# A change to a kernel

A Trainium2 kernel in raw Bass. Each change is traced through the code before it is run; then its result is given, and at the end why.

## The inputs

From the reference program:

~~~python
kernel_name = 'mk_gnn_preln_d2_gnn_r8_2c0e8a'
~~~

The reference program's inputs, by name, type and shape:

~~~text
x: float32 [3750, 256]
src: int32 [63750]
dst: int32 [63750]
edge_type_8: int32 [63750]
L0_gnn_conv_weights: float32 [8, 4, 256, 64]
L0_gnn_attn_l: float32 [8, 4, 64]
L0_gnn_attn_r: float32 [8, 4, 64]
L0_gnn_h_bias: float32 [256]
L1_gnn_W_in: float32 [256, 256]
L1_gnn_b_in: float32 [256]
L1_gnn_W_agg: float32 [3, 256, 256]
L1_gnn_W_self: float32 [3, 256, 256]
L1_gnn_b_hid: float32 [3, 256]
L1_gnn_W_out: float32 [256, 256]
L1_gnn_b_out: float32 [256]
~~~

## The kernel

This version passes the check below. Parts that the changes do not touch are left out, as marked.

~~~python
import concourse.bass as bass
from concourse import mybir
from collections import namedtuple
from contextlib import ExitStack, nullcontext
FP32 = mybir.dt.float32
BF16 = mybir.dt.bfloat16
F16 = mybir.dt.float16
I16 = mybir.dt.int16
I32 = mybir.dt.int32
ALU = mybir.AluOpType
ACT = mybir.ActivationFunctionType
AX = mybir.AxisListType
P = 128
N, E, F, R, H, D = 3750, 63750, 256, 8, 4, 64
# ... lines 15 to 22 left out
U, G = 12, 3
QT = 4
NQT = U // QT
UH = U * H
TB = U * G
# ... lines 28 to 33 left out
NS = T // U
PADSRC = NBLK * P
FE = F + H
RW = FE
# ... lines 38 to 40 left out
WK, CQ = 16, 512
NQ = P // WK
NREAL = -(-N // WK)
# ... lines 44 to 61 left out
class Chain:
    def __init__(self, eng, sem, before=0):
        self.eng, self.sem, self.before, self.n = eng, sem, before, 0
    def link(self, ins):
        ins.then_inc(self.sem, 1)
        self.n += 1
        self.eng.wait_ge(self.sem, self.before + self.n)
def gnn_kernel(nc, x, src, dst, etype, conv_w, attn_l, attn_r, h_bias, w_in, b_in, w_agg, w_self,
               b_hid, w_out, b_out, out):
    ctx = ExitStack()
    with ctx:
# ... lines 73 to 81 left out
        def sem(name):
            names[name] = names.get(name, 0) + 1
            s = nc.alloc_semaphore(f"{name}_{names[name]}")
            phase_sems.append(s)
            return s
# ... lines 87 to 113 left out
        PS = ctx.enter_context(nc.psum_tensor("PS", [P, 8, 512], FP32))
# ... lines 115 to 121 left out
        nodebase, nodeid, dsel = sb("nodebase", [P, NS]), sb("nodeid", [P, NS]), sb("dsel", [P, NS])
# ... lines 123 to 125 left out
        iota_w = sb("iota_w", [P, P])
# ... lines 127 to 169 left out
        built = Build(*[nc.alloc_semaphore(a) for a in ("pair_free", "pair_ready", "window_evicted")])
# ... lines 171 to 175 left out
        def shift_codes(dve, b):
            first, many = FIRST_W[b], BLOCK_W[b]
            dve.wait_ge(s_cl[b % 4], loaded(b))
            dve.wait_ge(built.pair, first * DEPTH + 1)
# ... lines 180 to 183 left out
        def window_dve(dve, w, k):
            dve.wait_ge(built.free, w * DEPTH + DEPTH)
            for j in range(DEPTH):
                s = (w * DEPTH + j) % RING
                dve.tensor_scalar(code[:, s, :], iota_c[:, 0:P], rel[:, k, j:j + 1], None, ALU.is_equal)
                dve.tensor_scalar(other[:, s, :], iota_c[:, :], pairs_in[:, w, j, 1:2], None, ALU.is_equal
                                  ).then_inc(built.pair, 1)
        def window_pe(pe, w):
            wait_past(pe, built.evicted, w + 1 - len(BBS))
            for j in range(DEPTH):
                s = (w * DEPTH + j) % RING
                pe.wait_ge(built.pair, w * DEPTH + (j + 2))
                pe.matmul(PS[:, BBS[w % len(BBS)], :], code[:, s, :], other[:, s, :], start=(j == 0), stop=(j == DEPTH - 1)
                          ).then_inc(built.free, 1)
        def window_act(act, w):
            act.wait_ge(built.free, w * DEPTH + (DEPTH + RING))
            wait_past(act, s_stored[w % KEPT_W], w // KEPT_W * 16)
            act.activation(counts[:, w % KEPT_W, :], PS[:, BBS[w % len(BBS)], :], ACT.Copy).then_inc(built.evicted, 1)
        def window_sp(sp, w):
            sp.wait_ge(built.evicted, w + 1)
# ... lines 204 to 219 left out
        s_io, s_c = sem("iotas"), sem("consts")
# ... lines 221 to 230 left out
        s_pad, s_rl, s_cv = sem("pads_set"), sem("rows_loaded"), sem("rows_converted")
        s_tail = sem("tails_set")
# ... lines 233 to 293 left out
        def tile_ends(flag=None):
            s_fc, s_tp, s_br = sem("ends_picked"), sem("ends_turned"), sem("ends_rowed")
# ... lines 296 to 317 left out
        s_k, s_ks = sem("check_steps"), sem("check_sum")
# ... lines 319 to 356 left out
        def sort_edges(flag, key_array, other_array):
# ... lines 358 to 367 left out
            s_z, s_l, s_e, s_a, s_pk, s_pp, s_pi, s_cp, s_is, s_sd, s_rl, s_rd = [sem(a) for a in (
# ... lines 369 to 372 left out
            with nc.Block() as block:
                @block.sync
                def _(sp):
                    with when(sp, flag):
# ... lines 377 to 384 left out
                        rows = rec_tab.rearrange("(t j) a -> t (j a)", j=P)
# ... lines 386 to 412 left out
                def _(dve):
                    with when(dve, flag):
# ... lines 415 to 458 left out
                        def pick(i, first=False):
                            for s in range(4):
                                if not first:
                                    dve.wait_ge(s_sc[s], i * 16)
                                dve.tensor_copy(idx4[:, s:s + 1], pos_i[:, bass.ds(i * 4 + s, 1)]).then_inc(s_cp, 1)
# ... lines 464 to 483 left out
        def tile_tables(c0, c1, flag=None):
            nc_ = c1 - c0
            cut_at = (c1 - c0) * P
            s_f, s_tt, s_te, s_mk, s_ms, s_bb, s_pa = (
                sem("rows_made"), sem("rows_turned"), sem("tiles_made"), sem("masks_made"), sem("masks_stored"),
                sem("base_spread"), sem("pairs_packed"))
# ... lines 490 to 493 left out
            with nc.Block() as block:
                @block.vector
                def _(dve):
                    with when(dve, flag):
# ... lines 498 to 516 left out
                        for i, to in enumerate((typ_t, dstloc, fidx_i, code_t, col_t)):
# ... lines 518 to 523 left out
                            while at < c1 * P:
# ... lines 525 to 534 left out
                                e.link(dve.tensor_tensor(
                                    to[:, at:end].rearrange("p (s u) -> p s u", s=many),
                                    got[:, at - c0 * P:end - c0 * P].rearrange("p (s u) -> p s u", s=many),
                                    nodebase[:, sub:sub + many].unsqueeze(2).to_broadcast(
# ... lines 539 to 552 left out
                def _(pool):
                    with when(pool, flag):
# ... lines 555 to 557 left out
                        c.link(pool.tensor_scalar(k, cut(key), BIG, None, ALU.mult))
                        c.link(pool.memset(m[:, :, 0, 0:1], 0.0))
                        c.link(pool.tensor_tensor(m[:, :, 0, 1:P], k[:, :, 0:P - 1], k[:, :, 1:P], ALU.subtract))
                        c.link(pool.tensor_tensor(m[:, :, 1, :], k[:, :, 0:1].to_broadcast([P, nc_, P]), k, ALU.subtract))
                        c.link(pool.tensor_tensor(m[:, :, 2, :], k, k[:, :, P - 1:P].to_broadcast([P, nc_, P]),
# ... lines 563 to 586 left out
        s_w, s_wc, s_ws, s_ri, s_rw, s_xz = (sem("window_steps"), sem("windows_counted"), sem("window_sums"),
                                             sem("row_masks"), sem("row_masks_stored"), sem("x_zeroed"))
# ... lines 589 to 601 left out
        with nc.Block() as block:
            @block.vector
            def _(dve):
                dve.memset(x_all[:, NBLK - 1:32, :], 0.0).then_inc(s_xz, 1)
                c = Chain(dve, s_w)
                starts = win_f[:, 0:NTW].unsqueeze(1).to_broadcast([P, CT, NTW])
                first = small[:, 51:51 + CT]
                c.link(dve.tensor_scalar(ends, key[:, :, GRAIN - 1:P:GRAIN], float(NQ), None, ALU.mult))
                for g in range(PARTS_T):
                    c.link(dve.tensor_tensor(ended[:, g, :, :], ends[:, :, g:g + 1].to_broadcast([P, CT, NTW]), starts,
                                             ALU.is_lt))
                c.link(dve.tensor_scalar(first, key[:, :, 0], float(NQ), -float(P), ALU.mult, ALU.add))
                c.link(dve.tensor_tensor(begun, first.unsqueeze(2).to_broadcast([P, CT, NTW]), starts, ALU.is_lt))
# ... lines 615 to 618 left out
                while at < T - DUP:
                    size = min(512, T - DUP - at)
                    c.link(dve.tensor_tensor(same_t[:, 0:size], base_r[0:1, at + DUP:at + DUP + size],
                                             base_r[0:1, at:at + size], ALU.is_equal))
# ... lines 623 to 629 left out
                c.link(dve.scalar_tensor_tensor(small[0:1, 29:30], small[0:1, 30:31], small[0:1, 26:27],
                                                small[0:1, 29:30], ALU.mult, ALU.add))
# ... lines 632 to 636 left out
                c.link(dve.tensor_scalar(edge0, PS[0:1, 7, 0:NTW], float(GRAIN), None, ALU.mult))
                c.link(dve.tensor_scalar(small[0:1, 35:36], small[0:1, 27:28], float(P), None, ALU.mult))
# ... lines 639 to 655 left out
                c.link(dve.tensor_scalar(small[0:1, 36:36 + NC - 1], iota_w[0:1, 1:NC], float(CW), None, ALU.mult))
                c.link(dve.tensor_tensor(
                    below, row.unsqueeze(1).to_broadcast([1, NC - 1, spots]),
                    small[0:1, 36:36 + NC - 1].unsqueeze(2).to_broadcast([1, NC - 1, spots]), ALU.is_lt))
# ... lines 660 to 681 left out
            def _(pool):
# ... lines 683 to 688 left out
                c.link(pool.tensor_scalar(csx[:, :, 1:U + 1], csx[:, :, 1:U + 1], BIG, None, ALU.mult))
                c.link(pool.memset(csx[:, :, 0:1], -BIG))
                c.link(pool.tensor_tensor(cbx[:, :, 0:U - 1], base3[:, :, 0:U - 1], base3[:, :, 1:U], ALU.subtract))
                c.link(pool.tensor_scalar(cbx[:, :, 0:U - 1], cbx[:, :, 0:U - 1], BIG, None, ALU.mult))
# ... lines 693 to 696 left out
                c.link(pool.tensor_scalar(cnx, cnx, BIG, None, ALU.mult))
            @block.sync
            def _(sp):
# ... lines 700 to 704 left out
                for buf, v in ((hb_b, h_bias), (bout_b, b_out)):
                    sp.dma_start(buf[:, :], v.rearrange("(o n) -> o n", o=1).to_broadcast([P, F])).then_inc(s_ld, 16)
# ... lines 707 to 712 left out
                for a, n in ((csx, U + 1), (cbx, U), (cnx, U)):
                    for h in range(H):
                        sp.dma_start(rm_tab[:, at:at + n].unsqueeze(0), a).then_inc(s_rw, 16)
                        at += n
                sp.wait_ge(s_rw, 16 * 3 * H)
# ... lines 718 to 720 left out
        def ln_stats(dve, rows, c, slot, stats_done, var_ready):
            for b in range(4):
                dve.bn_stats(stats[:, slot, b, :], rows(b)).then_inc(stats_done, 1)
# ... lines 724 to 727 left out
        def ln_finish(dve, rows, c, slot, std_done, rstd_done, hn_ready, to):
# ... lines 729 to 731 left out
            for b in range(4):
                dve.tensor_scalar(to[:, b, :], rows(b), mv[:, slot, b, 0:1], rstd[:, slot, b:b + 1],
                                  ALU.subtract, ALU.mult).then_inc(hn_ready, 1)
        s_bs, s_vr, s_sd, s_rs, s_hn, s_tp, s_ht, s_el, s_ee, s_et = [sem(x) for x in (
            "stats_done", "var_ready", "std_done", "rstd_done", "hn_ready", "hn_turned", "ht_ready",
            "el_ready", "el_kept", "el_stored")]
        s_pr, s_pp = sem("products"), sem("pool_products")
        with nc.Block() as block:
            @block.vector
            def _(dve):
                def x_rows(c):
                    return lambda b: x_all[:, bass.ds(c * 4 + b, 1), :].rearrange("p o f -> p (o f)")
                def keep(c, slot):
                    dve.wait_ge(s_el, c + 1)
                    dve.tensor_scalar(elr[:, bass.ds(c * 4, 4), :, :],
                                      PS[:, 4 + slot, 0:256].rearrange("p (b i n) -> p b i n", b=4, i=2),
                                      0.0, None, ALU.add).then_inc(s_ee, 1)
                def step(c, slot, first, last):
# ... lines 750 to 753 left out
                    ln_finish(dve, x_rows(c), c, slot, s_sd, s_rs, s_hn, hN[:, slot, :, :])
# ... lines 755 to 758 left out
                for i in range(2):
                    c.link(dve.tensor_tensor(prod[0], wc[:, 0, :], attn[i], ALU.mult))
                    for k in range(K2):
                        if k == 1:
                            dve.wait_ge(s_pp, i + 1)
                        c.link(dve.tensor_reduce(wlr[:, k, i * RH:(i + 1) * RH],
                                                 prod[k].rearrange("p (c d) -> p c d", d=D), AX.X, ALU.add))
# ... lines 766 to 771 left out
            def _(pool):
                pool.wait_ge(s_at, 16 * (K2 * R + 2))
                for i in range(2):
                    if i == 1:
                        pool.wait_ge(s_pr, 3)
                    pool.tensor_tensor(prod[1], wc[:, 1, :], attn[i], ALU.mult).then_inc(s_pp, 1)
            @block.scalar
            def _(act):
# ... lines 780 to 782 left out
                def step(c, slot, first, last):
# ... lines 784 to 791 left out
                    act.activation(hT[:, :, bass.ds(c * CW, CW)], banks, ACT.Relu).then_inc(s_ht, 1)
# ... lines 793 to 819 left out
            def _(sp):
                sp.wait_ge(s_ld, 16 * 4)
                def store(c, slot, first, last):
                    blocks = min(4, NBLK + 1 - 4 * c) if isinstance(c, int) else 4
                    sp.wait_ge(s_ee, c + 1)
                    sp.dma_start(er_tab[bass.ds(c * CW, blocks * P), :].rearrange("(b p) n -> p b n", p=P),
                                 elr[:, bass.ds(c * 4, blocks), 1, :]).then_inc(s_et, 16)
# ... lines 827 to 835 left out
        ring = work[:, 0:TB * RW].rearrange("p (s f) -> p s f", s=TB)
        onehot = stg[:, 0:U * P].rearrange("p (s n) -> p s n", s=U)
        onehotT = stg[:, U * P:2 * U * P]
        dst_b = stg[:, 3072:3072 + U * P // 2].bitcast(I16)
# ... lines 840 to 842 left out
        fout = stg[:, 7936:7936 + 2 * 2 * FE].rearrange("p (s r f) -> p s r f", s=2, r=2)
# ... lines 844 to 856 left out
        tsel = sb("tsel", [P, U, R, H])
        sc = sb("sc", [P, UH])
        mk = sb("mk", [UH, MW])
        fw, bw, top, shifted = [sb(a, [UH, P]) for a in ("fw", "bw", "top", "shifted")]
        cd = sb("cd", [UH, 2])
        rm = sb("rm", [1, RM])
        cs_row, cb_row, cn_row = (rm[:, 0:H * (U + 1)], rm[:, H * (U + 1):H * (2 * U + 1)], rm[:, H * (2 * U + 1):RM])
        a_row, p_row = [sb(a, [1, H * (U + 1)]) for a in ("a_row", "p_row")]
        q_row, c_row, d_row = [sb(a, [1, UH]) for a in ("q_row", "c_row", "d_row")]
        fac_x, fac = sb("fac_x", [1, 2 * H]), sb("fac", [1, 2 * H])
# ... lines 867 to 872 stand in the diff
        EXT = FE
        (s_fm, s_fe, s_hz, s_in, s_pr) = [nc.alloc_semaphore(a) for a in (
# ... lines 875 to 886 stand in the diff
             "rows_summed", "rows_ready", "rows_stored")]
        def settle(eng, i):
            if not isinstance(i, int):
                eng.sem_inc(passed, 1)
        def num(i, j, per, plus):
            return i * (G * per) + (j * per + plus)
        def after(i, j, d):
            return i + (j + d) // G, (j + d) % G
# ... lines 895 to 899 left out
        s_xl = [sem(f"x_loaded{i}") for i in range(2)]
# ... lines 901 to 926 left out
        with nc.Block() as block:
            @block.gpsimd
            def _(pool):
# ... lines 930 to 932 left out
                def gather(s, sem_, idx):
                    pool.indirect_dma_start(
                        out=ring[:, s, 0:FE], out_offset=None, in_=feat_tab[:, :],
                        in_offset=bass.IndirectOffsetOnAxis(ap=idx, axis=0)).then_inc(sem_, 16)
                with when(pool, 3):
                    for s in range(SUBS):
                        i, j = at(s)
                        for q in range(NQT):
                            if s >= G:
                                pool.wait_ge(s_gat, num(i, j, NQT, q + 1 - (G - 1) * NQT))
                            for u in range(q * QT, (q + 1) * QT):
                                gather(j * U + u, s_ga[j * NQT + q], fidx_i[:, s * U + u:s * U + u + 1])
                with when(pool, 2):
                    n = turns_of(pool)
                    def gathers(i, j):
                        for q in range(NQT):
                            pool.wait_ge(s_ix, num(i, j, NQT, q + 1))
                            settle(pool, i)
                            for u in range(j * U + q * QT, j * U + (q + 1) * QT):
# ... lines 952 to 957 left out
            def _(act):
                act.wait_ge(s_in, 7)
                w = 0
                for b in range(NBLK):
                    for cc in range(4):
# ... lines 963 to 969 left out
                        act.activation(fout[:, slot, :, 0:F], PS[:, cc, :].rearrange("p (r f) -> p r f", r=2), ACT.Copy
                                       ).then_inc(s_fe, 1)
                        act.copy(fout[:, slot, :, F:FE],
                                 elr[:, b, 0, 2 * cc * H:(2 * cc + 2) * H].rearrange("p (r h) -> p r h", r=2)
                                 ).then_inc(s_fe, 1)
                        act.wait_ge(s_fe, 2 * q + 2)
                        act.dma_start(feat_tab[0:PADSRC * R, :].rearrange("(n r) f -> n r f", r=R)[
                            b * P:(b + 1) * P, 2 * cc:2 * cc + 2, :], fout[:, slot, :, :]).then_inc(s_fs[slot], 16)
# ... lines 978 to 983 stand in the diff
                    for u in range(half * QT // 2, (half + 1) * QT // 2):
                        s = j * U + q * QT + u
                        for h in range(H):
                            a = ring[:, s, h * D:(h + 1) * D]
                            ins = act.activation(a, a, ACT.Copy, scale=ring[:, s, F + h:F + h + 1])
                    if half:
                        ins.then_inc(s_sa, 1)
                def index(i, j, q):
                    act.wait_ge(s_gat, num(i, j, NQT, q + 1 + NQT))
                    act.sem_inc(passed, 1)
                    t = (j * NQT + q) * QT
                    act.copy(idx_ring[:, t:t + QT], fidx_i[:, bass.ds(num(i, j, U, G * U + q * QT), QT)]).then_inc(s_ix, 1)
                def keep(i, j):
                    act.wait_ge(s_grp, num(i, j, 1, 2))
                    act.wait_ge(s_hs, num(i, j, 16, 16))
                    act.activation(outs[:, j, 0:EXT], PS[:, OUTS[j], 0:EXT], ACT.Copy).then_inc(s_ev, 1)
                def step(i, j, last=False):
                    nxt = after(i, j, 1)
                    for half in range(2):
                        scale(i, j, 2, half)
# ... lines 1004 to 1006 left out
                    if not last:
                        act.wait_ge(s_rs, num(i, j, 2, 2))
                        weigh(*nxt)
                    keep(i, j)
                    if not last:
                        act.wait_ge(s_ex, num(*nxt, 1, 2))
                        for half in range(2):
                            scale(*nxt, 1, half)
# ... lines 1015 to 1039 left out
                def begin(dynamic):
                    if dynamic:
                        for q in range(G * NQT):
                            act.copy(idx_ring[:, q * QT:(q + 1) * QT], fidx_i[:, q * QT:(q + 1) * QT]).then_inc(s_ix, 1)
                    weigh(0, 0)
                    act.wait_ge(s_ex, 2)
                    for half in range(2):
                        scale(0, 0, 1, half)
                walk(act, step, part, begin)
            @block.tensor
            def _(pe):
# ... lines 1051 to 1064 left out
                def er_of(i, j):
                    pe.wait_ge(s_oT, num(i, j, 1, 1))
# ... lines 1067 to 1069 left out
                    for u in range(U):
                        mm = pe.matmul(PS[:, ERB, u * RH:(u + 1) * RH], onehotT[:, u * P:(u + 1) * P], er_win[:, :],
                                       start=True, stop=True)
                    mm.then_inc(s_er, 1)
                def turn_scores(i, j):
                    pe.wait_ge(s_c1, num(i, j, 1, 1))
                    pe.wait_ge(s_ex, num(i, j, 1, 1))
# ... lines 1077 to 1088 left out
                def turn_back(i, j):
                    pe.wait_ge(s_c4, num(i, j, 1, 1))
                    settle(pe, i)
                    pe.transpose(BACK_PS, shifted[:, :], ident[0:UH, 0:UH]).then_inc(s_bk, 1)
                def old_row(i, j):
                    pe.wait_ge(s_ev, num(i, j, 1, 3))
                    if isinstance(i, int):
                        chosen = dsel[:, i * G + j:i * G + j + 1]
                    else:
                        pe.wait_ge(s_dc, num(i, j, 1, 1))
# ... lines 1099 to 1102 left out
                def quarter_sum(i, j, q):
# ... lines 1104 to 1108 left out
                    if q == 0:
                        pe.wait_ge(s_ev, num(i, j, 1, 1))
                        settle(pe, i)
                    for u in range(QT):
                        t = q * QT + u
                        mm = pe.matmul(PS[:, OUTS[j], 0:EXT], onehot[:, t, :], ring[:, j * U + t, 0:EXT],
                                       start=(t == 0), stop=(t == U - 1), skip_group_check=True)
                    mm.then_inc(s_gat, 1)
                def step(i, j, last=False):
                    nxt, far = after(i, j, 1), ahead(i, j)
                    if not last:
                        turn_scores(*nxt)
                    quarter_sum(i, j, 0)
                    if not last:
                        turn_ends(*nxt)
                    quarter_sum(i, j, 1)
                    if not last:
                        turn_carries(*nxt)
                    old_row(i, j)
                    quarter_sum(i, j, 2)
                    pe.wait_ge(s_rs, num(i, j, 2, 2))
                    settle(pe, i)
                    pe.matmul(PS[0:1, OUTS[j], 0:EXT], ones[0:1, 0:1], carried[:, 0:EXT], start=False, stop=True,
                              skip_group_check=True).then_inc(s_grp, 1)
                    if not last:
                        turn_back(*nxt)
                    if inside(*far):
                        er_of(*far)
                def part(c):
# ... lines 1138 to 1154 left out
                    for b in range(4):
                        for k in range(K2):
                            mm = pe.matmul(BOUND[:, b // 2, (b % 2) * F:(b % 2 + 1) * F],
# ... lines 1158 to 1170 left out
                pe.wait_ge(built.evicted, NREAL)
                walk(pe, step, part, begin)
            @block.vector
            def _(dve):
                dve.memset(outs[:, :, :], 0.0).then_inc(s_in, 1)
                dve.memset(pad_row[:, 0:F], 0.0).then_inc(s_in, 1)
                dve.memset(pad_row[:, F:FE], -BIG).then_inc(s_in, 1)
# ... lines 1178 to 1181 left out
                dve.sem_inc(built.free, RING)
                dve.sem_inc(built.pair, 1)
                dve.sem_inc(s_gat, NQT)
                for s in (s_er, s_sel, s_ex, s_grp):
                    dve.sem_inc(s, 1)
                dve.sem_inc(s_ev, G)
                dve.sem_inc(s_in, 1)
                w = 0
                for b in range(NBLK):
                    many = BLOCK_W[b]
                    shift_codes(dve, b)
# ... lines 1193 to 1204 stand in the diff
                        tmask[:, :, :], typ_t[:, tiles_of(i, j, 0, U)].unsqueeze(2).to_broadcast([P, U, R]),
                        iota_w[:, 0:R].unsqueeze(1).to_broadcast([P, U, R]), ALU.is_equal))
                    dve.wait_ge(s_er, num(i, j, 1, 2))
                    c.link(dve.tensor_tensor(tsel[:, :, :, :].rearrange("p u r h -> p (u r) h"),
                                             PS[:, ERB, 0:U * RH].rearrange("p (n h) -> p n h", h=H),
                                             tmask[:, :, :].rearrange("p u r -> p (u r)").unsqueeze(2)
                                             .to_broadcast([P, U * R, H]), ALU.mult))
                    dve.tensor_reduce(by_head(er_sel[:, j, :]).rearrange("p h t -> p t h"),
                                      tsel[:, :, :, :].rearrange("p u r h -> p u h r"), AX.X, ALU.add).then_inc(s_sel, 1)
                CHAIN = 12
                def score(i, j):
                    for q in range(NQT):
                        dve.wait_ge(s_ga[j * NQT + q], i * (16 * QT) + 16 * QT)
                    dve.wait_ge(s_sel, num(i, j, 1, 2))
                    er = by_head(er_sel[:, j, :]).rearrange("p h t -> p t h")
                    c = Chain(dve, s_kc, num(i, j, CHAIN, 0))
                    c.link(dve.tensor_tensor(by_head(sc[:, :]).rearrange("p h t -> p t h"),
                                             ring[:, j * U:(j + 1) * U, F:FE], er, ALU.add))
                    dve.scalar_tensor_tensor(sc[:, :], sc[:, :], SLOPE, sc[:, :], ALU.mult, ALU.max).then_inc(s_c1, 1)
                def scan(i, j):
# ... lines 1225 to 1230 left out
                    c = Chain(dve, s_kc, num(i, j, CHAIN, 1))
                    c.link(dve.tensor_tensor(top[:, :], fw[:, :], bw[:, :], ALU.max))
                def carry(i, j, first=False):
                    heads = lambda a: a[:, :].rearrange("p (h t) -> p h t", h=H)
                    dve.wait_ge(s_r, num(i, j, 1, 1))
                    if not first:
                        dve.wait_ge(s_fx, num(i, j, 1, 0))
                    c = Chain(dve, s_kc, num(i, j, CHAIN, 2))
                    c.link(dve.tensor_copy(heads(a_row)[:, :, 1:U + 1], by_head(A_PS)))
                    c.link(dve.tensor_tensor_scan(p_row[:, :], cs_row, a_row[:, :], -BIG, ALU.add, ALU.max))
                    c.link(dve.tensor_tensor_scan(q_row[:, ::-1], cb_row[:, ::-1], F_PS[:, ::-1], -BIG, ALU.add, ALU.max))
                    c.link(dve.tensor_tensor(heads(c_row), heads(p_row)[:, :, 0:U], by_head(cn_row), ALU.add))
                    dve.tensor_tensor(heads(d_row)[:, :, 0:U - 1], heads(q_row)[:, :, 1:U], by_head(cn_row)[:, :, 1:U],
                                      ALU.add).then_inc(s_c3, 1)
                    c.link(dve.tensor_tensor(fac_x[:, H:2 * H], heads(q_row)[:, :, 0], heads(c_row)[:, :, 0], ALU.max))
                    c.link(dve.tensor_tensor(fac_x[:, 0:H], heads(c_row)[:, :, 0], fac_x[:, H:2 * H], ALU.subtract))
                    c.link(dve.tensor_copy(heads(a_row)[:, :, 0], heads(p_row)[:, :, U]))
                def bring(i, j):
                    dve.wait_ge(s_fx, num(i, j, 1, 1))
                    dve.wait_ge(s_grp, num(i, j, 1, 1))
                    dve.tensor_tensor(carried[:, 0:F].rearrange("p (h d) -> p h d", h=H),
                                      ROW_PS[:, 0:F].rearrange("p (h d) -> p h d", h=H),
                                      fac[:, 0:H].unsqueeze(2).to_broadcast([1, H, D]), ALU.mult).then_inc(s_rs, 1)
                    dve.tensor_tensor(carried[:, F:EXT], ROW_PS[:, F:EXT], fac[:, 0:H], ALU.mult).then_inc(s_rs, 1)
                def shift(i, j, now=None):
                    dve.wait_ge(s_cd, num(i, j, 1, 1))
                    if now:
                        bring(*now)
                    c = Chain(dve, s_kc, num(i, j, CHAIN, 9))
                    c.link(dve.tensor_copy(cd[:, :], CD_PS))
                    c.link(dve.scalar_tensor_tensor(top[:, :], mk[:, P:2 * P], cd[:, 0:1], top[:, :], ALU.add, ALU.max))
                    c.link(dve.scalar_tensor_tensor(top[:, :], mk[:, 2 * P:MW], cd[:, 1:2], top[:, :], ALU.add, ALU.max))
                    dve.tensor_tensor(shifted[:, :], V_PS, top[:, :], ALU.subtract).then_inc(s_c4, 1)
# ... lines 1264 to 1277 stand in the diff
                    if not isinstance(i, int):
                        dve.tensor_copy(dcol[:, j:j + 1], dsel[:, bass.ds(num(i, j, 1, 0), 1)]).then_inc(s_dc, 1)
                    if not last:
                        score(*nxt)
                    onehots(i, j, NQT - 1)
                    if not last:
                        scan(*nxt)
                    if isinstance(i, int) and inside(*then):
                        select(*then)
                    if inside(*far):
                        make_turned(*far)
                    if not last:
# ... lines 1290 to 1301 stand in the diff
                    if c == NC:
                        return
                    xc = xb[c % 2]
                    dve.wait_ge(s_xl[c % 2], 32 * (c // 2) + 32)
                    dve.wait_ge(s_hl, 16 * c + 16)
                    k = Chain(dve, s_x1, X1_STEPS * c)
                    k.link(dve.tensor_scalar(rden[:, :, :], hin[:, :, F:EXT], 0.5, None, ALU.max))
                    k.link(dve.reciprocal(rden[:, :, :], rden[:, :, :]))
                    heads = hin[:, :, 0:F].rearrange("p b (h d) -> p b h d", h=H)
                    k.link(dve.tensor_tensor(heads, heads, rden[:, :, 0:H].unsqueeze(3).to_broadcast([P, 4, H, D]), ALU.mult))
                    k.link(dve.tensor_tensor(b4(xc), b4(xc), hb_b[:, :].unsqueeze(1).to_broadcast([P, 4, F]), ALU.add))
                    k.link(dve.tensor_tensor(b4(xc), b4(xc), hin[:, :, 0:F], ALU.add))
                    rows = lambda b: b4(xc)[:, b, :]
                    ln_stats(dve, rows, c, 0, s_bs, s_vr)
                    wait_past(dve, s_t2, c)
                    ln_finish(dve, rows, c, 0, s_sd2, s_rs2, s_hn, hn)
                    dve.wait_ge(s_hn, 4 * c + 4)
                    dve.tensor_tensor(b4(xc), b4(xc), bout_b[:, :].unsqueeze(1).to_broadcast([P, 4, F]), ALU.add
                                      ).then_inc(s_xb, 1)
                def begin(dynamic):
                    for v in range(2):
                        make_turned(0, v)
                        select(0, v)
                    if not dynamic:
                        make_turned(0, 2)
# ... lines 1327 to 1336 stand in the diff
                sp.wait_ge(s_in, 7)
                sp.dma_start(feat_tab[PADSRC * R:PADSRC * R + 1, :], pad_row[:, :]).then_inc(s_pr, 16)
                def load_x(c):
                    xc = b4(xb[c % 2])
                    if c == NC - 1:
                        sp.dma_start(xc[:, 0, :], x[c * CW:c * CW + P, :]).then_inc(s_xl[c % 2], 16)
                        sp.dma_start(xc[0:LAST, 1, :], x[c * CW + P:N, :]).then_inc(s_xl[c % 2], 16)
                    else:
                        sp.dma_start(xc, x[c * CW:(c + 1) * CW, :].rearrange("(b p) f -> p b f", p=P)
                                     ).then_inc(s_xl[c % 2], 32)
                w = 0
                for b in range(NBLK):
# ... lines 1349 to 1353 left out
                    if b < NC * 3 and b % 3 == 1:
                        at_row = b // 3 * CW
                        sp.dma_start(h_tab[at_row:at_row + CW, :].rearrange("(b p) f -> p b f", p=P),
                                     outs[:, 0:1, :].to_broadcast([P, 4, RW])).then_inc(s_hz, 16)
                    if b in (24, 26):
                        load_x((b - 24) // 2)
                    if b == 28:
                        sp.dma_start(a_tab[NREAL * P:NTW * P, :].rearrange("(w p) c -> p w c", p=P),
                                     outs[:, 0:1, 0:CQ // 2].bitcast(F16).to_broadcast([P, NTW - NREAL, CQ])
                                     ).then_inc(s_hz, 16)
                sp.wait_ge(s_hz, 16 * (NC + 1))
                sp.sem_inc(s_hs, 16 * G)
# ... lines 1366 to 1368 left out
                def base_of(i, j):
                    sp.load([base_held], base_i[0:1, bass.ds(num(i, j, 1, 0), 1)])
                    return sp.snap(base_held, min_val=0, max_val=N - 1)
                def load_dst(i, j):
                    wait_past(sp, s_oT, num(i, j, 1, 0))
                    settle(sp, i)
                    sp.dma_start(dst_b, dst_tab.rearrange("(o c) p j -> o (c p j)", o=1)[
                        :, bass.ds(num(i, j, U * P, 0), U * P)].to_broadcast([P, U * P])).then_inc(s_db, 16)
                def load_er(i, j):
                    sp.wait_ge(s_er, num(i, j, 1, 1))
                    settle(sp, i)
                    sp.dma_start(er_win[:, :], er_tab[bass.ds(base_of(i, j), P), :]).then_inc(s_ew, 16)
                def load_masks(i, j):
                    wait_past(sp, s_c4, num(i, j, 1, 0))
                    settle(sp, i)
                    rows = mask_tab.rearrange("c p n -> (c p) n")
                    for h in range(H):
                        sp.dma_start(mk[h * U:(h + 1) * U, :], rows[bass.ds(num(i, j, U, 0), U), :]).then_inc(s_mk, 16)
                    sp.dma_start(rm[:, :], rm_tab[bass.ds(num(i, j, 1, 0), 1), :]).then_inc(s_mk, 16)
                def store_group(i, j):
                    sp.wait_ge(s_ev, num(i, j, 1, 4))
                    settle(sp, i)
                    sp.wait_ge(s_hs, num(i, j, 16, 16 * G))
                    settle(sp, i)
                    sp.dma_start(h_tab[bass.ds(base_of(i, j), P), :], outs[:, j, :]).then_inc(s_hs, 16)
                def load_h(c, stores):
                    sp.wait_ge(s_hs, stores)
# ... lines 1396 to 1449 left out
                with when(sp, 2):
# ... lines 1451 to 1465 left out
                    for s, per in ((s_mk, 16 * (H + 1)), (s_db, 16), (s_ew, 16)):
                        sp.wait_ge(s, n * (G * per) + 2 * per)
                        sp.sem_inc(passed, 1)
                for k in range(KEPT_W):
                    sp.wait_ge(s_stored[k], 16 * ((NREAL + KEPT_W - 1 - k) // KEPT_W))
        end_phase()
        again = Build(*[sem(a) for a in ("pair_free", "pair_ready", "window_evicted")])
        s_rt, s_as, s_rs = sem("rest_taken"), sem("counts_stored"), sem("rest_stored")
        REAL = NTW
        past_held = {}
        def pairs_of(eng, w):
            if eng.engine not in past_held:
                past_held[eng.engine] = [eng.alloc_register(f"pairs{j}") for j in range(2)]
            eng.load(past_held[eng.engine], past_i[0:1, bass.ds(w, 2)])
            return [eng.snap(eng.snap(r) & 2047, min_val=0, max_val=T + NTW) for r in past_held[eng.engine]]
        def ring_slot(buf, p):
            return buf[:, bass.ds(p & (RING - 1), 1), :].rearrange("p o n -> p (o n)")
        with nc.Block() as block:
            @block.vector
            def _(dve):
                with when(dve, 1):
                    dve.sem_inc(s_rt, 1)
                    dve.sem_inc(again.free, RING)
                    dve.sem_inc(again.evicted, 1)
                    with dve.Fori(0, REAL) as w:
                        first, upto = pairs_of(dve, w)
                        lo = dve.value_load(lo_i[0:1, bass.ds(w, 1)], min_val=0, max_val=T - 1)
                        with dve.Fori(first, upto) as p:
                            t = (p - first + lo).with_bounds(min_val=0, max_val=T - 1)
                            dve.wait_ge(again.free, p + 1)
                            dve.tensor_scalar(ring_slot(code, p), iota_c[:, 0:P], win_f[:, bass.ds(w, 1)],
                                              code_t[:, bass.ds(t, 1)], ALU.add, ALU.is_equal)
                            dve.tensor_scalar(ring_slot(other, p), iota_c[:, :], col_t[:, bass.ds(t, 1)], None,
                                              ALU.is_equal).then_inc(again.pair, 1)
                        dve.wait_ge(again.evicted, w + 2)
                        dve.wait_ge(s_rs, w * 16 + 16)
# ... lines 1502 to 1504 left out
            def _(pe):
                with when(pe, 1):
                    with pe.Fori(0, REAL) as w:
# ... lines 1508 to 1516 left out
                        pe.wait_ge(again.evicted, w + 2)
# ... lines 1518 to 1520 left out
            def _(act):
                with when(act, 1):
                    with act.Fori(0, REAL) as w:
# ... lines 1524 to 1526 left out
                        act.activation(counts[:, 0, :], PS[:, BBS[0], :], ACT.Copy).then_inc(again.evicted, 1)
            @block.sync
            def _(sp):
                with when(sp, 1):
                    sp.sem_inc(s_as, 16)
                    sp.sem_inc(s_rs, 16)
                    with sp.Fori(0, REAL) as w:
                        sp.wait_ge(again.evicted, w + 2)
                        sp.dma_start(a_tab[bass.ds(w * P, P), :], counts[:, 0, :]).then_inc(s_as, 16)
                        sp.wait_ge(s_rt, w + 2)
                        sp.dma_start(res_tab[bass.ds(w * P, P), :], counts[:, 1, :]).then_inc(s_rs, 16)
                    sp.wait_ge(s_as, REAL * 16 + 16)
                    sp.wait_ge(s_rs, REAL * 16 + 16)
# ... lines 1540 to 1546 left out
        y_sb = [kept(f"y_sb{i}", [P, NBLK, 3, F], BF16) for i in range(2)]
# ... lines 1548 to 1552 left out
        rows_in = kept("rows_in", [P, 2, KB, F])
        mean = kept("mean", [P, K2, CQ])
        left = kept("left", [P, 4, F])
# ... lines 1556 to 1561 left out
        (s_dp, s_da, s_dg, s_rg, s_rv, s_yh, s_yr, s_ym, s_y0, s_use, s_mean, s_self, s_sum, s_h, s_rows, s_hi, s_tf,
         s_mid, s_lo, s_rf, s_rl) = [sem(a) for a in (
# ... lines 1564 to 1566 left out
        s_yl = [sem(f"y0_loaded{i}") for i in range(2)]
        s_al = [sem(f"a_loaded{i}") for i in range(SLOTS)]
        s_xl = [sem(f"x1_loaded{i}") for i in range(2)]
        s_ot = [sem(f"out_stored{i}") for i in range(2)]
        with nc.Block() as block:
            @block.sync
            def _(sp):
# ... lines 1574 to 1593 left out
                for ug in range(NU):
# ... lines 1595 to 1606 left out
                    with sp.If(flag > 0):
                        with sp.Fori(0, NBLK) as kb:
# ... lines 1609 to 1612 left out
                            sp.dma_start(r_sb[:, 0:n], by_q(res_tab)[u, bass.ds(kb * P, P), 0:n]).then_inc(s_rl, 16)
# ... lines 1614 to 1646 left out
            def _(pe):
# ... lines 1648 to 1658 left out
                def rows(ug):
# ... lines 1660 to 1662 left out
                    for b in range(blocks_of[u]):
                        for k in range(K2):
                            mm = pe.matmul(PS[:, 6 + b // 2, (b % 2) * F:(b % 2 + 1) * F],
# ... lines 1666 to 1720 left out
            def _(dve):
# ... lines 1722 to 1752 left out
                for ug in range(NU):
# ... lines 1754 to 1764 left out
                    dve.tensor_tensor(mean[:, :, 0:n], SUMS(ug, n),
                                      rdeg[:, u, 0:n].unsqueeze(1).to_broadcast([P, K2, n]), ALU.mult).then_inc(s_mean, 1)
# ... lines 1767 to 1802 left out
~~~

## The check

Each version is built for the chip and then run in the instruction-level simulator with its race detector on. The run must end, and the outputs must be finite and agree with the reference within bounds. A version can fail by a data race, a semaphore race, a deadlock, NaN or inf, wrong values, a read of memory that it has not written, or a refusal by the build. The simulator fills memory that was never written with NaN and refuses most reads of bytes that still belong to an earlier tile. The race detector takes semaphore waits and drains, with what follows from them, as order. Queue order serves between TensorE's matmuls and transposes, except in the row-tile case below; on another engine it does not order a compute instruction's write after an earlier compute instruction's read, whatever the distance. It also counts as data races, when nothing orders them, two engines on one PSUM bank and 32-partition quadrant, reads included; two matmuls from different row tiles of one tiling mode into one bank and quadrant; and two Pool instructions in which different Q7 cores both read or both write the same 16 partitions, the cores being counted from each operand's start partition. A wait on an engine's compute instruction covers its earlier compute instructions. Most reads of SBUF or PSUM bytes last written under another tensor's name are refused, padding included.

## Change 1, to the kernel above

~~~diff
--- before.py
+++ after.py
@@ -867,6 +867,8 @@
         carried = sb("carried", [1, RW])
         pad_row = sb("pad_row", [1, FE])
         rden = sb("rden", [P, 4, H])
+        IOTA_PS, ONE_PS = PS[:, 4, 0:P], PS[:, 4, P:P + 1]
+        WEIGHT_PS = PS[:, 4, 2 * P:2 * P + QT * H].rearrange("p (t h) -> p t h", h=H)
         V_PS, A_PS, F_PS = PS[0:UH, CHB, 0:P], PS[0:1, CHB, 128:128 + UH], PS[0:1, CHB, 176:176 + UH]
         CD_PS, BACK_PS, ROW_PS = PS[0:UH, CHB, 224:226], PS[:, CHB, 0:UH], PS[0:1, CHB, 226:226 + FE]
         by_head = lambda a: a.rearrange("p (h t) -> p h t", h=H)
@@ -875,12 +877,13 @@
             "feat_summed", "feat_kept", "h_zeroed", "step_buffers_set", "pad_row_stored")]
         s_fs = [nc.alloc_semaphore(f"feat_stored{i}") for i in range(2)]
         (s_ix, s_gat, s_sa, s_sd, s_oh, s_db, s_ew, s_oT, s_er, s_sel, s_mk, s_c1, s_v, s_c2, s_r, s_c3, s_cd, s_c4,
-         s_bk, s_ex, s_fx, s_rs, s_grp, s_ev, s_hs, s_kc, s_kp, s_dc) = [sem(a) for a in (
+         s_bk, s_ex, s_fx, s_rs, s_grp, s_ev, s_hs, s_kc, s_kp, s_dc, s_ip) = [sem(a) for a in (
              "idx_ready", "quarter_summed", "quarters_scaled", "first_quarter_scaled", "onehots_ready", "dst_loaded",
              "er_window_loaded", "onehotT_ready", "er_ready", "er_selected", "masks_loaded", "scores_ready",
              "scores_turned", "rows_scanned", "ends_rowed", "carries_ready", "carries_turned", "shifted_ready",
              "shifted_turned", "weights_ready", "carry_factor_ready", "carried_ready", "group_summed", "group_kept",
-             "group_stored", "chain_links", "select_links", "row_chosen")]
+             "group_stored", "chain_links", "select_links", "row_chosen",
+             "psum_constants_set")]
         (s_w, s_hl, s_sx, s_x1, s_xb, s_bs, s_vr, s_sd2, s_rs2, s_hn, s_t2, s_ht, s_wi, s_h0, s_t3, s_tb, s_st) = [sem(a) for a in (
              "weights_loaded", "h_loaded", "x1_stored", "x1_steps", "x1_biased", "stats_done", "var_ready",
              "std_done", "rstd_done", "hn_ready", "hn_turned", "ht_ready", "input_layer_summed", "h0_kept",
@@ -978,6 +981,7 @@
                 def weigh(i, j):
                     tiles = ring[:, j * U:(j + 1) * U, F:FE]
                     act.wait_ge(s_bk, num(i, j, 1, 1))
+                    act.activation(WEIGHT_PS, by_head(BACK_PS)[:, :, 0:QT].rearrange("p h t -> p t h"), ACT.Exp)
                     act.activation(tiles, by_head(BACK_PS).rearrange("p h t -> p t h"), ACT.Exp).then_inc(s_ex, 1)
                     act.activation(fac[:, 0:H], fac_x[:, 0:H], ACT.Exp).then_inc(s_fx, 1)
                 def scale(i, j, q, half):
@@ -1193,12 +1197,16 @@
                     for k in range(many):
                         window_dve(dve, w + k, k)
                     w += many
+                dve.wait_ge(built.evicted, NREAL)
+                dve.tensor_copy(IOTA_PS, iota_w[:, :]).then_inc(s_ip, 1)
+                dve.memset(ONE_PS, 1.0).then_inc(s_ip, 1)
+                dve.wait_ge(s_ip, 2)
                 tiles_of = lambda i, j, q, n: bass.ds(num(i, j, U, q * QT), n)
                 def make_turned(i, j):
                     dve.wait_ge(s_db, num(i, j, 16, 16))
                     dve.wait_ge(s_er, num(i, j, 1, 1))
-                    dve.tensor_scalar(onehotT, dst_b, nodeid[:, bass.ds(num(i, j, 1, 0), 1)], None, ALU.is_equal
-                                      ).then_inc(s_oT, 1)
+                    dve.scalar_tensor_tensor(onehotT, dst_b, nodeid[:, bass.ds(num(i, j, 1, 0), 1)],
+                                             ONE_PS.to_broadcast([P, U * P]), ALU.is_equal, ALU.mult).then_inc(s_oT, 1)
                 def select(i, j):
                     c = Chain(dve, s_kp, num(i, j, 2, 0))
                     c.link(dve.tensor_tensor(
@@ -1264,14 +1272,14 @@
                 def onehots(i, j, q):
                     dve.wait_ge(s_gat, num(i, j, NQT, q + 1))
                     dve.tensor_tensor(
-                        onehot[:, q * QT:(q + 1) * QT, :], iota_w[:, :].unsqueeze(1).to_broadcast([P, QT, P]),
+                        onehot[:, q * QT:(q + 1) * QT, :], IOTA_PS.unsqueeze(1).to_broadcast([P, QT, P]),
                         dstloc[:, tiles_of(i, j, q, QT)].unsqueeze(2).to_broadcast([P, QT, P]), ALU.is_equal
                     ).then_inc(s_oh, 1)
                 def scale(i, j):
                     dve.wait_ge(s_ex, num(i, j, 1, 2))
                     tiles = slice(j * U, j * U + QT)
                     rows = ring[:, tiles, 0:F].rearrange("p u (h d) -> p u h d", h=H)
-                    dve.tensor_tensor(rows, rows, ring[:, tiles, F:FE].unsqueeze(3).to_broadcast([P, QT, H, D]), ALU.mult
+                    dve.tensor_tensor(rows, rows, WEIGHT_PS.unsqueeze(3).to_broadcast([P, QT, H, D]), ALU.mult
                                       ).then_inc(s_sd, 1)
                 def step(i, j, last=False):
                     nxt, then, far = after(i, j, 1), after(i, j, 2), ahead(i, j)
@@ -1290,12 +1298,12 @@
                         carry(*nxt)
                         onehots(*nxt, 0)
                         shift(*nxt, now=(i, j))
-                        onehots(*nxt, 1)
                     else:
                         dve.wait_ge(s_cd, num(*nxt, 1, 1))
                         bring(i, j)
                     if not last:
                         scale(*nxt)
+                        onehots(*nxt, 1)
                     if not isinstance(i, int):
                         select(*then)
                 def part(c):
@@ -1327,10 +1335,10 @@
                     score(0, 0)
                     scan(0, 0)
                     carry(0, 0, first=True)
+                    onehots(0, 0, 0)
                     shift(0, 0)
-                    onehots(0, 0, 0)
+                    scale(0, 0)
                     onehots(0, 0, 1)
-                    scale(0, 0)
                 walk(dve, step, part, begin)
             @block.sync
             def _(sp):
~~~

### Trace

1. The hunks in order.
- Names: `IOTA_PS` (columns 0:128), `ONE_PS` (column 128) and `WEIGHT_PS` (columns 256:288) are views of PSUM bank 4.
- Semaphores: `s_ip`, "psum_constants_set".
- ACT `weigh`: an extra Exp into `WEIGHT_PS`.
- DVE set-up: waits `built.evicted`, writes the two constants, waits `s_ip` 2. `make_turned` becomes `scalar_tensor_tensor` with `ONE_PS`.
- DVE `onehots` reads `IOTA_PS`; `scale` reads `WEIGHT_PS`.
- DVE `step`: `onehots(*nxt, 1)` moves behind `scale(*nxt)`.
- DVE `begin`: `onehots(0,0,0)` moves before `shift`, `onehots(0,0,1)` behind `scale`.

2. Operand legality. `onehots` has one PSUM input, `IOTA_PS`; `dstloc` is in SBUF. `make_turned` has `dst_b` in SBUF, the pointer scalar `nodeid` in SBUF and `ONE_PS` in PSUM. `scale` has `rows` in SBUF and `WEIGHT_PS` in PSUM. The Trainium skill's PSUM page allows a VectorE instruction one tensor input from PSUM, and none takes two. `PS` is FP32, so the copy, the memset and the Exp write 4-byte elements. The bank needs 288 of 512 columns. The engines are DVE and ACT, never Pool.

3. Shapes and values. `QT` = 4, `U` = 12, `NQT` = 3, H = 4. `WEIGHT_PS` is [P, 4, 4] as (t, h) at columns 256:272, since QT*H is 16; step 1's 256:288 is corrected to that. The Exp source `by_head(BACK_PS)[:, :, 0:QT]`, rearranged to "p t h", is [P, 4, 4], for tiles 0 to 3. `scale` takes `tiles = slice(j*U, j*U+QT)`, the same four, and broadcasts over D = 64. The weights equal those in `ring`, without passing through the ring's storage. `make_turned` computes (dst == nodeid) * 1.0 with the argument order used in `score`, and `ONE_PS` [P, 1] broadcasts to 1536. Values stand. `IOTA_PS` holds the same integers 0 to 127.

4. First writes. `IOTA_PS` and `ONE_PS` are written before `walk`, and `dve.wait_ge(s_ip, 2)` needs both increments, so the DVE read-after-write has a semaphore. `WEIGHT_PS` is first read in `scale(0,0)`, which waits `s_ex` at `num(0,0,1,2)` = 2. The seed gives 1 and the `tiles` Exp of `weigh(0,0)` gives the second. The `WEIGHT_PS` Exp precedes it on ACT, and a wait on an engine's compute instruction covers its earlier compute ones.

5. Can set-up meet the window work on bank 4? If `BBS` holds bank 4, PE writes it and ACT reads it. `window_act` waits `built.free` for its window's matmuls, then increments `built.evicted`; DVE waits for `NREAL`, so both are ordered before the copy. The feature pass uses `PS[:, cc, :]`, banks 0 to 3. Could the new wait hang? `pe.wait_ge(built.evicted, NREAL)` already stands before PE's walk, and DVE has made every window's codes before its own wait. Evictions need PE's window matmuls and SP's stores, none of which is produced later by DVE in the lines shown.

6. DVE reads of bank 4 against ACT's `WEIGHT_PS` write: is every pair ordered, disjoint columns included? The write in `weigh(*nxt)` waits `s_bk` for nxt. `turn_back` waits `s_c4` for nxt, whose increment is on the last instruction of `shift(*nxt)`. So all DVE work up to that shift precedes the write: `onehots(i,j,2)`, `make_turned(*far)`, `onehots(*nxt,0)`, the previous `scale` and the `onehots(i,j,1)` behind it. The next DVE instruction after the shift that touches bank 4 is `scale(*nxt)`, behind its `s_ex` wait. The moved `onehots(*nxt,1)` follows it, and that is what the move secures: in the old place it would have met the Exp with nothing between.

7. The same at the edges. In `begin`, `make_turned`, `select`, `score`, `scan`, `carry` and `onehots(0,0,0)` precede `shift(0,0)`; `scale(0,0)` waits 2, then `onehots(0,0,1)`. A middle trip, (i,1) to (i,2): `scale` waits `3i+4`, the increment of `weigh(i,2)`. In the last step the else branch runs `bring` only, with no bank 4 access, and ACT skips `weigh`. The dynamic `select(*then)` falls behind `scale` and reads `ERB`.

8. Does the move make a cycle? `scale(*nxt)` needs `s_ex`, thus `weigh(*nxt)`, thus `s_rs` from `bring` inside `shift` and `s_bk` from PE's `turn_back(*nxt)`, which comes after `quarter_sum(i,j,2)` and the carried matmul. PE there needs the one-hots of (i,j), all issued earlier. Quarter 1 of nxt is summed only in PE's next step. `onehots(0,1,1)` waits `s_gat` 3 + 2 = 5: the seed of 3 plus quarters 0 and 1 of (0,0). In `begin`, the waits of 1 and 2 are met by the seed. No cycle appears.

9. `s_oh` keeps its order, since quarters 0, 1 and 2 are still issued in sequence. `dst_b` reuse still goes through `s_oT`, now on the new instruction.

10. Is bank 4 free during the walk? The walk uses `OUTS` (three banks), `ERB`, `CHB` and the two banks of `BOUND`, seven if distinct; their definitions, and the transposes in `part`, are in left-out lines. Nothing printed places a walk access in bank 4. The printed `PS[:, 4 + slot, ...]` belongs to an earlier block, and `PS[:, 6 + b // 2, ...]` to a later one. The reorder around a single shared bank fits one spare bank, but that is not proof.

11. Weighing. No printed line gives a fault. The riskiest new access is ACT's Exp into `WEIGHT_PS` beside DVE's reads of the same bank, closed by `s_c4` to `s_bk` on one side and `dve.wait_ge(s_ex, num(i, j, 1, 2))` on the other. The residual risk is another walk user of bank 4, which would first show as a race. The forecast is a pass.

Verdict before the run: it passes the check (chance of passing: 68 in 100).

### Result

The version passed the check. It also gave the right result on a Trainium2 chip.

## Why change 1 passed

A near version failed with a data race:

~~~text
PsumBankConflict: PSUM bank conflict (core 0): Activation WRITE(PS) and the earlier DVE READ(PS) both use PSUM bank 4, partitions 0-31, and nothing orders them: the earlier instruction is DVE instruction #1700 and engine Activation is only synchronized with DVE instructions through #1699.
Prior Instruction I-18569 : DVE TensorTensor wait:S[quarter_summed_1]>=1 out=[dt.float32@stg_set:[[9216, 128], [1, 512]]] in=[dt.float32@PS_set+2048:[[4096, 128], [0, 4], [1, 128]], dt.float16@dstloc_set:[[896, 128], [1, 4], [0, 128]]] op=AluOpType.is_equal  update:S[onehots_ready_1]++1
[cut]
~~~

From that version to this one:

~~~diff
--- before.py
+++ after.py
@@ -1336,6 +1336,6 @@
                     scan(0, 0)
                     carry(0, 0, first=True)
+                    onehots(0, 0, 0)
                     shift(0, 0)
-                    onehots(0, 0, 0)
                     scale(0, 0)
                     onehots(0, 0, 1)
~~~

The easiest place to break is the prologue in `begin`. `weigh` now writes `WEIGHT_PS`, and `onehots` reads `IOTA_PS` in the same bank 4. The check counts two engines on one bank and 32-partition quadrant as a race when nothing orders them, reads included, and the Trainium skill's PSUM page says such a collision is a hardware error even at disjoint columns.

ACT's cover for the DVE reads up to the end of `shift` is a chain. The last instruction of `shift` increments `s_c4`, `turn_back` waits for it and increments `s_bk`, and `weigh` waits `s_bk`. Whatever DVE issues before that instruction is covered; what follows is not, until `scale` waits `s_ex`. Here `onehots(0, 0, 0)` stands before `shift(0, 0)`, so it is covered.

The near version put it after. The message names a DVE read with `S[quarter_summed_1]>=1` at `PS_set+2048`, which is bank 4 (4 × 512). That is `onehots(0, 0, 0)`, instruction #1700, while ACT was synchronized only through #1699, by the code the end of `shift(0, 0)`. The ACT instruction is not identified; it is likely the Exp into `WEIGHT_PS` in `weigh(0, 0)`. The near version on a chip: not run.

In the loop the same rule holds: `onehots(*nxt, 0)` precedes `shift(*nxt, now=(i, j))`, and `onehots(*nxt, 1)` follows `scale(*nxt)`.

The trace in hindsight. The forecast was right. Step 6 decided it, with step 7 applying the same chain to `begin`; together they name the order that the near version breaks.

Step 2 is false: "The bank needs 288 of 512 columns". `WEIGHT_PS` ends at 256 + 4 × 4 = 272. Step 1's "columns 256:288" is the same slip, which step 3 corrects without going back to step 2.

Step 10 rested on left-out lines: the definitions of `OUTS`, `ERB`, `CHB` and `BOUND`, and the lines of `part`. The simulator pass settles that no unordered access to bank 4 was found in that run. The separate chip run gave the right result.

To carry over. When a change makes one engine write a PSUM bank that another engine reads, even at other columns, find the instruction whose increment the writer's wait descends from, in the prologue as well as the loop. Where it is a compute instruction of the reading engine, check that each such read is issued before that instruction or after a wait on the write.
